# Routing steps on the Vector engine shortened, feed-forward weight loads and their waits moved later, pipeline prologue reordered

A Trainium2 kernel in raw Bass, reviewed for correctness before it was run.

## The reference

~~~python
import numpy as np
import jax
import jax.numpy as jnp
def _softmax(x, axis=-1):
    return jax.nn.softmax(x, axis=axis)
def _gelu(x):
    return jax.nn.gelu(x, approximate=True)
def _silu(x):
    return jax.nn.silu(x)
def _sigmoid(x):
    return jax.nn.sigmoid(x)
def _layernorm(x, axis=-1, eps=1e-05):
    m = jnp.mean(x, axis=axis, keepdims=True)
    v = jnp.var(x, axis=axis, keepdims=True)
    return (x - m) / jnp.sqrt(v + eps)
def _scatter_add(tgt, idx, src, axis=0):
    return tgt.at[idx].add(src)
def _segment_sum(src, seg, n):
    return jax.ops.segment_sum(src, seg, n)
kernel_name = 'mk_seq_postln_d1_jaxref_r8_0adee2'
def setup_inputs(seed: int=0):
    np.random.seed(seed)
    _w = jnp.asarray
    def _L0_attn_setup():
        import jax, jax.numpy as jnp
        import numpy as np
        B, N, EMBED, HEADS = (1, 256, 128, 16)
        HD = EMBED // HEADS
        BASE = 10000.0
        EPS = 1e-05
        def _rope(t):
            d = t.shape[-1]
            n = t.shape[-2]
            inv_freq = 1.0 / BASE ** (jnp.arange(0, d, 2, dtype=jnp.float32) / d)
            pos = jnp.arange(n, dtype=jnp.float32)
            ang = pos[:, None] * inv_freq[None, :]
            cos = jnp.concatenate([jnp.cos(ang), jnp.cos(ang)], axis=-1)
            sin = jnp.concatenate([jnp.sin(ang), jnp.sin(ang)], axis=-1)
            t1, t2 = (t[..., :d // 2], t[..., d // 2:])
            rot = jnp.concatenate([-t2, t1], axis=-1)
            return t * cos + rot * sin
        key = jax.random.key(seed)
        ks = jax.random.split(key, 7)
        s = EMBED ** (-0.5)
        return {'x': jax.random.normal(ks[0], (B, N, EMBED), dtype=jnp.float32), 'Wq': jax.random.normal(ks[1], (EMBED, EMBED), dtype=jnp.float32) * s, 'Wk': jax.random.normal(ks[2], (EMBED, EMBED), dtype=jnp.float32) * s, 'Wv': jax.random.normal(ks[3], (EMBED, EMBED), dtype=jnp.float32) * s, 'Wo': jax.random.normal(ks[4], (EMBED, EMBED), dtype=jnp.float32) * s, 'Wg1': jax.random.normal(ks[5], (EMBED, HD), dtype=jnp.float32) * s, 'Wg2': jax.random.normal(ks[6], (HD, EMBED), dtype=jnp.float32) * HD ** (-0.5), 'ln_w': jnp.ones((EMBED,), dtype=jnp.float32), 'ln_b': jnp.zeros((EMBED,), dtype=jnp.float32)}
    _L0_attn_in = _L0_attn_setup()
    def _L0_ffn_setup():
        import jax, jax.numpy as jnp
        import numpy as np
        B, S = (4, 64)
        H = 128
        I = 352
        E = 8
        K = 2
        IS = 176
        key = jax.random.key(seed)
        ks = jax.random.split(key, 8)
        def init(k, shape, fan_in):
            return (jax.random.normal(k, shape, jnp.float32) / np.sqrt(fan_in)).astype(jnp.float32)
        return {'hidden_states': jax.random.normal(ks[0], (B, S, H), jnp.float32), 'gate_w': init(ks[1], (H, E), H), 'Wg': init(ks[2], (E, H, I), H), 'Wu': init(ks[3], (E, H, I), H), 'Wd': init(ks[4], (E, I, H), I), 'Sg': init(ks[5], (H, IS), H), 'Su': init(ks[6], (H, IS), H), 'Sd': init(ks[7], (IS, H), IS)}
    _L0_ffn_in = _L0_ffn_setup()
    _d = {'L0_attn_x': _L0_attn_in['x'], 'L0_attn_Wq': _L0_attn_in['Wq'], 'L0_attn_Wk': _L0_attn_in['Wk'], 'L0_attn_Wv': _L0_attn_in['Wv'], 'L0_attn_Wo': _L0_attn_in['Wo'], 'L0_attn_Wg1': _L0_attn_in['Wg1'], 'L0_attn_Wg2': _L0_attn_in['Wg2'], 'L0_attn_ln_w': _L0_attn_in['ln_w'], 'L0_attn_ln_b': _L0_attn_in['ln_b'], 'L0_ffn_gate_w': _L0_ffn_in['gate_w'], 'L0_ffn_Wg': _L0_ffn_in['Wg'], 'L0_ffn_Wu': _L0_ffn_in['Wu'], 'L0_ffn_Wd': _L0_ffn_in['Wd'], 'L0_ffn_Sg': _L0_ffn_in['Sg'], 'L0_ffn_Su': _L0_ffn_in['Su'], 'L0_ffn_Sd': _L0_ffn_in['Sd']}
    _x0 = _d['L0_attn_x']
    _d['L0_attn_x'] = jax.random.normal(jax.random.fold_in(jax.random.key(seed), 1), (4, 1024, 128), dtype=_x0.dtype)
    del _x0
    return _d
def reference(L0_attn_x, L0_attn_Wq, L0_attn_Wk, L0_attn_Wv, L0_attn_Wo, L0_attn_Wg1, L0_attn_Wg2, L0_attn_ln_w, L0_attn_ln_b, L0_ffn_gate_w, L0_ffn_Wg, L0_ffn_Wu, L0_ffn_Wd, L0_ffn_Sg, L0_ffn_Su, L0_ffn_Sd):
    def _L0_attn_ref(x, Wq, Wk, Wv, Wo, Wg1, Wg2, ln_w, ln_b):
        import jax, jax.numpy as jnp
        import numpy as np
        B, N, EMBED, HEADS = (1, 256, 128, 16)
        HD = EMBED // HEADS
        BASE = 10000.0
        EPS = 1e-05
        def _rope(t):
            d = t.shape[-1]
            n = t.shape[-2]
            inv_freq = 1.0 / BASE ** (jnp.arange(0, d, 2, dtype=jnp.float32) / d)
            pos = jnp.arange(n, dtype=jnp.float32)
            ang = pos[:, None] * inv_freq[None, :]
            cos = jnp.concatenate([jnp.cos(ang), jnp.cos(ang)], axis=-1)
            sin = jnp.concatenate([jnp.sin(ang), jnp.sin(ang)], axis=-1)
            t1, t2 = (t[..., :d // 2], t[..., d // 2:])
            rot = jnp.concatenate([-t2, t1], axis=-1)
            return t * cos + rot * sin
        b, n, _ = x.shape
        q = jax.nn.silu(x @ Wq)
        k = jax.nn.silu(x @ Wk)
        v = x @ Wv
        split = lambda t: t.reshape(b, n, HEADS, HD).transpose(0, 2, 1, 3)
        q, k, v = (split(q), split(k), split(v))
        q = _rope(q)
        k = _rope(k)
        energy = jnp.einsum('bhnd,bhmd->bhnm', q, k)
        mask = jnp.tril(jnp.ones((n, n), dtype=energy.dtype))
        energy = energy * mask
        out = jnp.einsum('bhnm,bhmd->bhnd', energy, v)
        out = out.transpose(0, 2, 1, 3).reshape(b, n, EMBED)
        gate = jax.nn.sigmoid(x @ Wg1 @ Wg2)
        out = out * gate
        mu = out.mean(axis=-1, keepdims=True)
        var = ((out - mu) ** 2).mean(axis=-1, keepdims=True)
        out = (out - mu) / jnp.sqrt(var + EPS) * ln_w + ln_b
        return out @ Wo
    def _L0_ffn_ref(hidden_states, gate_w, Wg, Wu, Wd, Sg, Su, Sd):
        import jax, jax.numpy as jnp
        import numpy as np
        B, S = (4, 64)
        H = 128
        I = 352
        E = 8
        K = 2
        IS = 176
        b, s, h = hidden_states.shape
        x = hidden_states.reshape(-1, h)
        T = x.shape[0]
        logits = x @ gate_w
        top_v, top_i = jax.lax.top_k(logits, K)
        top_p = jax.nn.softmax(top_v, axis=-1)
        combine = jnp.zeros((T, E), x.dtype).at[jnp.arange(T)[:, None], top_i].add(top_p)
        g = jnp.einsum('th,ehi->tei', x, Wg)
        u = jnp.einsum('th,ehi->tei', x, Wu)
        d = jnp.einsum('tei,eih->teh', jax.nn.silu(g) * u, Wd)
        expert_out = jnp.einsum('te,teh->th', combine, d)
        shared = jax.nn.silu(x @ Sg) * (x @ Su) @ Sd
        return (expert_out + shared).reshape(b, s, h)
    x = L0_attn_x
    x = _layernorm(x + _L0_attn_ref(x, L0_attn_Wq, L0_attn_Wk, L0_attn_Wv, L0_attn_Wo, L0_attn_Wg1, L0_attn_Wg2, L0_attn_ln_w, L0_attn_ln_b), axis=-1)
    x = _layernorm(x + _L0_ffn_ref(x, L0_ffn_gate_w, L0_ffn_Wg, L0_ffn_Wu, L0_ffn_Wd, L0_ffn_Sg, L0_ffn_Su, L0_ffn_Sd), axis=-1)
    return x
_drawn_inputs = setup_inputs
def setup_inputs(seed=0):
    import zlib
    import numpy as np
    out = dict(_drawn_inputs(seed))
    spreads = {'L0_attn_ln_w': (1.0, 0.2), 'L0_attn_ln_b': (0.0, 0.1)}
    factors = {}
    for name, (base, spread) in spreads.items():
        noise = np.random.default_rng([zlib.crc32(name.encode()), seed]).standard_normal(out[name].shape)
        drawn = base * np.exp(spread * noise) if base else spread * noise
        out[name] = jnp.asarray(drawn.astype(out[name].dtype))
    for name, factor in factors.items():
        out[name] = (out[name] * factor).astype(out[name].dtype)
    return out
~~~

## The kernel before

This version passed the check below.

Parts that the change does not touch are left out, as marked.

~~~python
import math
from contextlib import ExitStack
import numpy as np
import concourse.bass as bass
from concourse import mybir
TOKENS, CH, HEADS, HD = 4096, 128, 16, 8
P = 128
TILES = TOKENS // P
SEQ = 1024
BATCH_TILES = SEQ // P
EPS = 1e-5
ROWS_PER_HEAD = 32
BLOCKS = 4
U = 4
EXPERTS, TOP, INNER, SHARED = 8, 2, 352, 176
IC = 3
SC = 2
SLOTS = 2 * P
REGION = TOKENS + SLOTS
SLOT_TILES = 40
DUMMY = SLOT_TILES - TOP * TOKENS // SLOTS
ROW = 132
DEST, WEIGHT = 128, 129
PEEL, TAIL, AFTER = 3, 1, 8
GROUPS = TILES // 4
FINALS, FT = 8, TILES // 8
YROWS = TOP * TOKENS + (EXPERTS + DUMMY) * SLOTS
def constants():
# ... lines 29 to 34 left out
    tab = lambda a: np.tile(a.reshape(BATCH_TILES, P, d).transpose(1, 0, 2), (1, TOKENS // SEQ, 1)).reshape(P, TILES * d)
# ... lines 36 to 39 left out
    keep = np.tile(((np.arange(TILES) + 1) % BATCH_TILES != 0).astype(f)[None, :], (P, 1))
    center = 0.5 * (np.eye(P) - 1.0 / P)
    parts = {"cos": tab(cos), "sin": tab(sin), "tri": tri, "own": own, "keep": keep, "center": center,
             "iota": np.tile(np.arange(EXPERTS)[None, :], (P, 1)),
             "first": np.tile(np.arange(EXPERTS)[None, :] * REGION, (P, 1)),
             "row": np.arange(P)[:, None],
             "small": np.tile(np.array([[CH * EPS, EPS, -0.5]]), (P, 1))}
# ... lines 47 to 61 left out
_, CONST_AT = constants()
CONST_W = sum(w for _, w in CONST_AT.values())
def build(nc, x, xT, Wqkv, Wg1T, Wg2, Wo, ln, gate_w, Wg, Wu, Wd, Sgu, Sd, consts, halves, indices, pads, out):
    f32, f16, i32, u32 = mybir.dt.float32, mybir.dt.float16, mybir.dt.int32, mybir.dt.uint32
    ALU, ACT, AX = mybir.AluOpType, mybir.ActivationFunctionType, mybir.AxisListType
    ctx = ExitStack()
    with ctx:
        sb = lambda n, s, d=f32: ctx.enter_context(nc.sbuf_tensor(n, s, d))
        ps = lambda n, s, d=f32: ctx.enter_context(nc.psum_tensor(n, s, d))
        sem = lambda n: ctx.enter_context(nc.semaphore(n))
        cst = sb("cst", [P, CONST_W])
        C = lambda k: cst[:, CONST_AT[k][0]:CONST_AT[k][0] + CONST_AT[k][1]]
# ... lines 74 to 79 left out
        wo = sb("wo", [P, P]); wos = sb("wos", [P, P]); lnbb = sb("lnbb", [P, P]); ones = sb("ones", [P, P])
        rhs2 = sb("rhs2", [P, 2 * P])
        brow = sb("brow", [P, P])
        gw = sb("gw", [P, 8]); gwh = sb("gwh", [P, 8], f16); gwl = sb("gwl", [P, 8], f16)
        x_sb = sb("x_sb", [P, TILES, P])
        x1 = sb("x1", [P, TILES, P])
        lg = sb("lg", [P, U, 8]); mx = sb("mx", [P, 2, 8]); ix = sb("ix", [P, 2, 8], u32); ef = sb("ef", [P, 2, TOP])
        oh = sb("oh", [P, 2, TOP, EXPERTS]); chosen = sb("chosen", [P, 2, EXPERTS], f16)
        gap = sb("gap", [P, U]); tw = sb("tw", [P, U])
        base = sb("base", [P, EXPERTS]); pe_ = sb("pe_", [P, 2, EXPERTS]); pr = sb("pr", [P, 2, TOP, EXPERTS]); pf = sb("pf", [P, 2, TOP])
        place = sb("place", [P, U, TOP], u32)
        pay = sb("pay", [P, U, TOP, ROW])
        ends = sb("ends", [P, EXPERTS], i32)
        cnt = sb("cnt", [P, EXPERTS]); nti = sb("nti", [P, EXPERTS], i32); ntj = sb("ntj", [P, EXPERTS], i32)
        nt = [sb(f"nt{n}", [P, EXPERTS]) for n in range(4)]
        ge = sb("ge", [P, EXPERTS]); gn = sb("gn", [P, EXPERTS]); te = sb("te", [P, 8]); tab = sb("tab", [P, 2], i32)
# ... lines 96 to 103 left out
        rows = nc.dram_tensor("rows", [(EXPERTS + 1) * REGION, ROW], f32).ap()
        ydram = nc.dram_tensor("ydram", [YROWS, P], f32).ap()
# ... lines 106 to 128 left out
        hS = em[:, :, :, :].rearrange("p a h n -> p (a h n)")[:, 0:4 * 512].rearrange("p (a c n) -> p a c n", a=2, c=2)
        sS = em[:, :, :, :].rearrange("p a h n -> p (a h n)")[:, 2048:4096].rearrange("p (a c n) -> p a c n", a=2, c=2)
        whf, wlf = wh[:, :, :, :].rearrange("p e g n -> p (e g n)"), wl[:, :, :, :].rearrange("p e g n -> p (e g n)")
        wdf = wd[:, :, :].rearrange("p e n -> p (e n)")
        wh3, wl3 = wh[:, :, :, :].rearrange("p e g n -> p (e g) n"), wl[:, :, :, :].rearrange("p e g n -> p (e g) n")
        wst3 = wst[:, :, :, :].rearrange("p e g n -> p (e g) n")
        FFN_LOADS = 16 * 9
        y1 = bass.AP(wst, offset=0, ap=[[EXPERTS * 2 * INNER, P], [P, TILES], [1, P]])
        pay16 = lambda k: pay[:, k, :, 0:P].bitcast(f16)
        def vdiag(k):
            return bass.AP(vexp, offset=k * 4 * P, ap=[[U * 4 * P, P], [P + HD, 4], [32, 4], [1, HD]])
        b_in = ps("b_in", [P, 4 * P]); b_t = ps("b_t", [P, 8, P], f16)
        b_es = ps("b_es", [P, 4, 4 * P])
# ... lines 142 to 151 left out
        rank_ps, total_ps = b_p[:, 3 * P + 8:3 * P + 16], b_p[:, 3 * P + 16:3 * P + 24]
        weights_loaded = sem("weights_loaded"); x_loaded = sem("x_loaded"); xT_loaded = [sem(f"xT_loaded{k}") for k in range(U)]
        setup_act = sem("setup_act"); setup_products = sem("setup_products"); setup_dve = sem("setup_dve"); setup_pool = sem("setup_pool")
        attended = sem("attended"); base_moved = sem("base_moved"); base_set = sem("base_set")
        choice_marked = sem("choice_marked"); cos_done = sem("cos_done"); delta_done = sem("delta_done")
        delta_kept = sem("delta_kept"); delta_masked = sem("delta_masked"); dummy_rows_stored = sem("dummy_rows_stored")
        expert_found = sem("expert_found"); expert_numbered = sem("expert_numbered")
        expert_y_done = sem("expert_y_done")
        ffn_loaded = sem("ffn_loaded"); fill_rows_stored = sem("fill_rows_stored")
        final_moments = sem("final_moments"); final_rstd = sem("final_rstd"); final_stats = sem("final_stats")
        final_var_eps = sem("final_var_eps"); first_added = sem("first_added"); gap_done = sem("gap_done")
        gap_tanh_done = sem("gap_tanh_done"); gate_tanh_done = sem("gate_tanh_done"); gated = sem("gated")
        hidden_done = sem("hidden_done")
        logits_copied = sem("logits_copied"); logits_done = sem("logits_done"); max_found = sem("max_found")
        meta_copied = sem("meta_copied"); normalised = sem("normalised"); one_hot_done = sem("one_hot_done")
        out_stored = sem("out_stored"); place_picked = sem("place_picked"); place_summed = sem("place_summed")
        projected = sem("projected"); bank_p_written = sem("bank_p_written"); qkT_copied = sem("qkT_copied")
        qk_hi_done = sem("qk_hi_done"); qk_lo_done = sem("qk_lo_done"); qk_silu_done = sem("qk_silu_done")
        qk_turned = sem("qk_turned"); rank_based = sem("rank_based")
        roped = sem("roped"); second_added = sem("second_added"); shared_added = sem("shared_added")
        shared_gate_done = sem("shared_gate_done"); shared_hidden_done = sem("shared_hidden_done"); shared_silu_done = sem("shared_silu_done")
        shared_up_done = sem("shared_up_done"); shared_y_done = sem("shared_y_done"); sin_done = sem("sin_done")
# ... lines 174 to 176 left out
        v_hi_done = sem("v_hi_done"); v_lo_done = sem("v_lo_done"); v_spread = sem("v_spread")
        weights_hi_done = sem("weights_hi_done"); weights_lo_done = sem("weights_lo_done"); weights_padded = sem("weights_padded")
        x1T_copied = sem("x1T_copied"); x1_done = sem("x1_done"); x1_hi_done = sem("x1_hi_done")
        x1_lo_done = sem("x1_lo_done"); x1_moments = sem("x1_moments")
        x1_stats = sem("x1_stats")
        x_biased = sem("x_biased"); x_summed = sem("x_summed")
        var_eps_done = sem("var_eps_done"); powers_done = sem("powers_done")
        zeroed = sem("zeroed"); odd_added = sem("odd_added"); final_recip = sem("final_recip"); x1_packed = sem("x1_packed")
        expert_up_done = [sem(f"expert_up_done{c}") for c in range(IC)]; expert_silu_done = [sem(f"expert_silu_done{c}") for c in range(IC)]
        energies_done = [sem(f"energies_done{h}") for h in range(2)]; masked = [sem(f"masked{h}") for h in range(2)]
        rows_scattered = [sem(f"rows_scattered{k}") for k in range(U)]
        slots_loaded = [sem(f"slots_loaded{k}") for k in range(U)]
        placed = [sem(f"placed{k}") for k in range(U)]; weighed = [sem(f"weighed{k}") for k in range(U)]
# ... lines 190 to 211 left out
        def _(sp):
            sp.dma_start(cst[:, :], consts).then_inc(weights_loaded, 16)
            sp.dma_start(w_in[:, 0:3 * P], Wqkv).then_inc(weights_loaded, 16)
            sp.dma_start(wo[:, :], Wo).then_inc(weights_loaded, 16)
            sp.dma_start(lnc[:, :], ln).then_inc(weights_loaded, 16)
            for k in range(U):
                sp.dma_start(xTr[:, k, :], xT[:, k * P:(k + 1) * P]).then_inc(xT_loaded[k], 16)
            for b in range(4):
                sp.dma_start(x_sb[:, 8 * b:8 * b + 8, :], x[SEQ * b:SEQ * (b + 1), :].rearrange("(t p) c -> p t c", p=P)).then_inc(x_loaded, 16)
            sp.dma_start(ind[:, :], indices).then_inc(ffn_loaded, 16)
            sp.dma_start(sst_[:, :, :], Sgu).then_inc(ffn_loaded, 16)
            sp.dma_start(wst[:, :, 0, :], Wg.rearrange("e h i -> h e i")).then_inc(ffn_loaded, 16)
            sp.dma_start(wst[:, :, 1, :], Wu.rearrange("e h i -> h e i")).then_inc(ffn_loaded, 16)
            wdv = wd[:, :, :].rearrange("p e (c h) -> p e c h", c=IC)
            for c in range(IC):
                n = min(P, INNER - c * P)
                sp.dma_start(wdv[0:n, :, c, :], Wd[:, c * P:c * P + n, :].rearrange("e i h -> i e h")).then_inc(ffn_loaded, 16)
            sp.dma_start(sd[:, 0, :], Sd[0:P, :]).then_inc(ffn_loaded, 16)
            sp.dma_start(sd[0:SHARED - P, 1, :], Sd[P:SHARED, :]).then_inc(ffn_loaded, 16)
            sp.dma_start(rows[EXPERTS * REGION:EXPERTS * REGION + DUMMY * SLOTS, :], pads[EXPERTS * SLOTS:, :]).then_inc(dummy_rows_stored, 16)
            with sp.Fori(0, TILES // U - 1) as i:
                for j in range(U):
                    sp.wait_ge(projected, U * i + j + 1)
                    sp.dma_start(xTr[:, j, :], xT[:, bass.ds((U * i + j + U) * P, P)]).then_inc(xT_loaded[j], 16)
            sp.wait_ge(table_made, 1)
            for e in range(EXPERTS // 2):
                end = sp.value_load(ends[0:1, e:e + 1], min_val=0, max_val=EXPERTS * REGION)
                sp.dma_start(rows[bass.ds(end, SLOTS), :], pads[e * SLOTS:(e + 1) * SLOTS, :]).then_inc(fill_rows_stored, 16)
            sp.wait_ge(table_made, 2)
            sp.dma_start(tabr[0:1, :], tab[:, :]).then_inc(table_loaded, 16)
            sp.wait_ge(table_loaded, 16)
            for k in range(U):
                sp.wait_ge(rows_scattered[k], 2 * 16 * (TILES // U))
            sp.wait_ge(fill_rows_stored, 16 * EXPERTS)
            sp.wait_ge(dummy_rows_stored, 16)
            def load(i, j):
                t = U * i + j
                at = sp.value_load(tabr[0:1, bass.ds(2 * t, 1)], min_val=0, max_val=EXPERTS * REGION + (DUMMY - 1) * SLOTS)
                at = sp.snap(at)
                if exists(t - U, SLOT_TILES):
                    sp.wait_ge(slots_turned, t - U + 1)
                    sp.wait_ge(meta_copied, t - U + 1)
                    sp.wait_ge(table_loaded, 16)
                sp.dma_start(xin[:, j, :, :], rows[bass.ds(at, SLOTS), :].rearrange("(b p) w -> p b w", p=P)).then_inc(slots_loaded[j], 16)
            steps(sp, load, SLOT_TILES, 0, 2, 1)
            for k in range(U):
# ... lines 258 to 262 left out
            for q in range(FINALS):
                sp.wait_ge(normalised, FT * (q + 1))
                sp.dma_start(out[q * FT * P:(q + 1) * FT * P, :].rearrange("(t p) c -> p t c", p=P), x1[:, FT * q:FT * q + FT, :]).then_inc(out_stored, 16)
            sp.wait_ge(out_stored, 16 * FINALS)
        @block.tensor
        def _(pe):
# ... lines 269 to 272 left out
            nc.tensor.matmul(b_p[:, 2 * P:3 * P], lnbb[:, :], wo[:, :], start=True, stop=True).then_inc(setup_products, 1)
            def proj(i, j, lag):
                ok, t, k, r = stage(i, j, lag)
                if not ok:
                    return
                pe.wait_ge(xT_loaded[k], 16 * (r + 1))
                if exists(t - 1):
                    pe.wait_ge(v_hi_done, t)
                nc.tensor.matmul(b_in[:, 0:3 * P], xTr[:, k, :], w_in[:, 0:3 * P], start=True, stop=True)
                nc.tensor.matmul(b_in[:, 3 * P:], w_in[:, 3 * P:], xTr[:, k, :], start=True, stop=True).then_inc(projected, 1)
            def qk_turn(i, j, lag):
                ok, t, k, r = stage(i, j, lag)
# ... lines 285 to 377 left out
            def x1_turn(i, j, lag):
                ok, t, k, r = stage(i, j, lag)
                if not ok:
                    return
                pe.wait_ge(x1_lo_done, t + 1)
                nc.tensor.transpose(x1T_ps[:, 0:P], x1hl[:, k % 2, 0, :], idh)
                return nc.tensor.transpose(x1T_ps[:, P:2 * P], x1hl[:, k % 2, 1, :], idh)
            pe.wait_ge(setup_act, 4)
            for lag in (0, 1, 2):
                proj(0, 0, lag)
            qk_turn(0, 0, 0)
            def shared_up(q):
                for c in range(SC):
                    if q:
                        pe.wait_ge(shared_hidden_done, 2 * q - 1 + c)
                    for gu in range(2):
                        bank = b_e[2 * gu + c][:, :]
                        w, wlo = sh[:, gu, c * P:(c + 1) * P], sl[:, gu, c * P:(c + 1) * P]
# ... lines 396 to 409 left out
            def shared(q):
                if q == 0:
                    pe.wait_ge(weights_hi_done, 1); pe.wait_ge(weights_lo_done, 1)
                    pe.wait_ge(weights_padded, 4); pe.wait_ge(ffn_loaded, FFN_LOADS)
                    for pair in range(2):
                        pe.wait_ge(masked[pair], TILES)
# ... lines 416 to 434 left out
            pe.wait_ge(shared_hidden_done, 2 * GROUPS); pe.wait_ge(shared_added, GROUPS)
            pe.wait_ge(weights_hi_done, 1 + EXPERTS); pe.wait_ge(weights_lo_done, 1 + EXPERTS)
            pe.wait_ge(base_moved, TILES)
            def turn(i, j, lag):
# ... lines 439 to 485 left out
        def _(act):
# ... lines 487 to 507 left out
            def gate_v(i, j, lag):
# ... lines 509 to 520 left out
                nc.scalar.activation(vh[:, k, :], b_in[:, 2 * P:3 * P], ACT.Copy).then_inc(v_hi_done, 1)
            def hi16(i, j, lag):
                ok, t, k, r = stage(i, j, lag)
                if not ok:
# ... lines 525 to 539 left out
            def x1T_copy(i, j, lag):
# ... lines 541 to 543 left out
                act.wait_ge(bank_p_written, t + 4)
                nc.scalar.activation(x1Tr[:, :, bass.ds(t * P, P)], x1T_ps.rearrange("p (a c) -> p a c", a=2), ACT.Copy).then_inc(x1T_copied, 1)
            def squares(i, j, lag):
                ok, t, k, r = stage(i, j, lag)
# ... lines 548 to 553 left out
            def logit_out(i, j, lag):
# ... lines 555 to 558 left out
                if exists(t - 2):
                    act.wait_ge(expert_found, t - 1)
                nc.scalar.activation(lg[:, k, :], lg_ps, ACT.Copy).then_inc(logits_copied, 1)
            def payload(i, j, lag):
                ok, t, k, r = stage(i, j, lag)
# ... lines 564 to 581 left out
            def split_shared():
                act.wait_ge(ffn_loaded, FFN_LOADS)
                nc.scalar.activation(sh[:, :, 0:SHARED], sst_[:, :, :], ACT.Copy).then_inc(weights_hi_done, 1)
            def split(e):
                nc.scalar.activation(wh[:, e, :, 0:INNER], wst[:, e, :, :], ACT.Copy).then_inc(weights_hi_done, 1)
            def x1hi(i, j, lag):
                ok, t, k, r = stage(i, j, lag)
                if not ok:
                    return
                act.wait_ge(x1_done, t + 1)
                if exists(t - 2):
                    act.wait_ge(bank_p_written, t + 2); act.wait_ge(x1_packed, t - 1)
                nc.scalar.activation(x1hl[:, k % 2, 0, :], x1[:, t, :], ACT.Copy).then_inc(x1_hi_done, 1)
            for lag in (0, 1, 2):
                silu_qk(0, 0, lag); gate_v(0, 0, lag)
            hi16(0, 0, 0); hi16(0, 0, 1)
            qkT_copy(0, 0, 0)
            def shared(q):
                for c in range(SC):
                    act.wait_ge(shared_gate_done, 2 * q + c + 1)
                    if q >= 2:
                        act.wait_ge(shared_hidden_done, 2 * (q - 2) + c + 1)
                    elif q == 0 and c == 0:
                        act.wait_ge(attended, TILES)
                    nc.scalar.activation(sS[:, q % 2, c, :], b_e[c][:, :], ACT.Silu).then_inc(shared_silu_done, 1)
            def body(i, j):
# ... lines 608 to 611 left out
                logit_out(i, j, -6)
                x1T_copy(i, j, -5)
                squares(i, j, -2)
                silu_qk(i, j, 3)
                qkT_copy(i, j, 1)
                payload(i, j, -5)
                if isinstance(i, int) and step == 1:
                    split_shared()
                if isinstance(i, int) and step >= TILES:
                    split(step - TILES)
                x1hi(i, j, -3)
                weights(i, j, -6)
                gate_v(i, j, 3)
# ... lines 625 to 628 left out
            for e in range(EXPERTS // 2, EXPERTS):
                end = act.value_load(ends[0:1, e:e + 1], min_val=0, max_val=EXPERTS * REGION)
                act.dma_start(rows[bass.ds(end, SLOTS), :], pads[e * SLOTS:(e + 1) * SLOTS, :]).then_inc(fill_rows_stored, 16)
            for q in range(AFTER - 1, GROUPS):
                shared(q)
            def silu(i, j):
# ... lines 635 to 639 left out
                for c in range(IC):
                    act.wait_ge(expert_up_done[c], t + 1)
                    nc.scalar.activation(sg[:, j % 2, c, :], up_banks[j % 2][c][:, 0:SLOTS], ACT.Silu).then_inc(expert_silu_done[c], 1)
            def scale(i, j, lag):
                ok, t, k, r = stage(i, j, lag, SLOT_TILES)
# ... lines 645 to 662 left out
        def _(dve):
            dve.wait_ge(weights_loaded, 128)
            nc.vector.memset(ones[:, :], 1.0).then_inc(setup_dve, 1)
            nc.vector.tensor_copy(base[:, :], C("first")).then_inc(base_set, 1)
            nc.vector.memset(wh3[:, :, INNER:], 0.0).then_inc(weights_padded, 1)
            nc.vector.memset(wl3[:, :, INNER:], 0.0).then_inc(weights_padded, 1)
            nc.vector.memset(sh[:, :, SHARED:], 0.0).then_inc(weights_padded, 1)
            nc.vector.memset(sl[:, :, SHARED:], 0.0).then_inc(weights_padded, 1)
            nc.vector.tensor_scalar(wos[:, :], wo[:, :], lnc[:, 0:1], None, ALU.mult).then_inc(setup_dve, 1)
            dve.wait_ge(setup_dve, 1)
# ... lines 673 to 711 left out
            def dmask(i, j, lag):
# ... lines 713 to 725 left out
                nc.vector.scalar_tensor_tensor(out=dm[:, j % 2, :], in0=sacc[:, j % 2, :], scalar=keep, in1=dmk[:, :],
                                               op0=ALU.mult, op1=ALU.add).then_inc(delta_masked, 1)
            def gate(i, j, lag):
                ok, t, k, r = stage(i, j, lag)
# ... lines 730 to 734 left out
                nc.vector.scalar_tensor_tensor(out=og[:, k % 2, :], in0=th[:, k, :], scalar=1.0, in1=outT,
                                               op0=ALU.add, op1=ALU.mult).then_inc(gated, 1)
            def tail(i, j, lag, part):
                ok, t, k, r = stage(i, j, lag)
                if not ok:
                    return
                k2 = k % 2
                if part == 1:
                    dve.wait_ge(powers_done, t + 1)
                    nc.vector.scalar_tensor_tensor(out=xp[:, k2, :], in0=p2[:, P:2 * P], scalar=rstd[:, k2, 0:1], in1=x_sb[:, t, :],
                                                   op0=ALU.mult, op1=ALU.add).then_inc(x_summed, 1)
                if part == 2:
                    dve.wait_ge(x_summed, t + 1)
                    nc.vector.bn_stats(st6[:, k2, :], xp[:, k2, :]).then_inc(x1_stats, 1)
                if part == 3:
                    nc.vector.bn_aggr(stat[:, 1 - k2, 1:3], st6[:, k2, :]).then_inc(x1_moments, 1)
                if part == 5:
                    dve.wait_ge(powers_done, t + 2)
                    nc.vector.tensor_scalar(x1[:, t, :], xp[:, k2, :], stat[:, 1 - k2, 1:2], rstd[:, 1 - k2, 1:2],
                                            ALU.subtract, ALU.mult).then_inc(x1_done, 1)
                if part == 6:
                    dve.wait_ge(x1_hi_done, t + 1)
                    nc.vector.tensor_tensor(x1hl[:, k2, 1, :], x1[:, t, :], x1hl[:, k2, 0, :], ALU.subtract).then_inc(x1_lo_done, 1)
            def route(i, j, lag, part):
                ok, t, k, r = stage(i, j, lag)
# ... lines 760 to 762 left out
                if part == 0:
                    dve.wait_ge(weights_loaded, 128)
                    nc.vector.max(mx[:, k2, :], lg[:, k, :]).then_inc(max_found, 1)
                if part == 1:
                    dve.wait_ge(weights_loaded, 128)
                    dve.wait_ge(max_found, t + 1)
                    nc.vector.max_index(ix[:, k2, :], mx[:, k2, :], lg[:, k, :]).then_inc(expert_found, 1)
                    if exists(t - U):
                        dve.wait_ge(weighed[k], r)
                    nc.vector.tensor_tensor(gap[:, k:k + 1], mx[:, k2, 0:1], mx[:, k2, 1:2], ALU.subtract).then_inc(gap_done, 1)
                if part == 2:
                    dve.wait_ge(expert_found, t + 1)
                    nc.vector.tensor_copy(ef[:, k2, :], ix[:, k2, 0:TOP]).then_inc(expert_numbered, 1)
                if part == 3:
                    dve.wait_ge(expert_numbered, t + 1)
                    nc.vector.tensor_tensor(oh[:, k2, :, :], C("iota").unsqueeze(1).broadcast_to([P, TOP, EXPERTS]),
                                            ef[:, k2, :].unsqueeze(2).broadcast_to([P, TOP, EXPERTS]), ALU.is_equal).then_inc(one_hot_done, 1)
                if part == 4:
                    dve.wait_ge(one_hot_done, t + 1)
                    if exists(t - 2):
                        dve.wait_ge(bank_p_written, t + 4)
                    nc.vector.tensor_tensor(chosen[:, k2, :], oh[:, k2, 0, :], oh[:, k2, 1, :], ALU.add).then_inc(choice_marked, 1)
                if part == 5:
                    dve.wait_ge(bank_p_written, t + 6)
                    if exists(t - 1):
                        dve.wait_ge(base_moved, t)
                    nc.vector.tensor_tensor(pe_[:, k2, :], rank_ps, base[:, :], ALU.add).then_inc(rank_based, 1)
                    dve.wait_ge(rank_based, t + 1)
                    nc.vector.tensor_tensor(base[:, :], total_ps, base[:, :], ALU.add).then_inc(base_moved, 1)
                if part == 6:
                    dve.wait_ge(rank_based, t + 1)
                    nc.vector.tensor_tensor(pr[:, k2, :, :], oh[:, k2, :, :], pe_[:, k2, :].unsqueeze(1).broadcast_to([P, TOP, EXPERTS]),
                                            ALU.mult).then_inc(place_picked, 1)
                if part == 7:
                    dve.wait_ge(place_picked, t + 1)
                    nc.vector.tensor_reduce(pf[:, k2, :], pr[:, k2, :, :], AX.X, ALU.add).then_inc(place_summed, 1)
                if part == 8:
                    dve.wait_ge(place_summed, t + 1)
                    if exists(t - U):
                        dve.wait_ge(rows_scattered[k], 32 * r)
                    nc.vector.tensor_copy(place[:, k, :], pf[:, k2, :])
                    nc.vector.tensor_copy(pay[:, k, :, DEST:DEST + 1].bitcast(i32), ind[:, bass.ds(TOP * t, TOP)].unsqueeze(2)).then_inc(placed[k], 1)
            for lag in (0, 1):
                rope_cos(0, 0, lag); rope_add(0, 0, lag); rope_lo(0, 0, lag)
            rope_cos(0, 0, 2)
            dve.wait_ge(ffn_loaded, FFN_LOADS)
            dve.wait_ge(x_loaded, 64); dve.wait_ge(setup_act, 4)
            def shared_add(q):
                dve.wait_ge(shared_y_done, q + 1)
                dve.wait_ge(x1_hi_done, 4 * q + 4)
                xq = x1[:, 4 * q:4 * q + 4, :].rearrange("p t c -> p (t c)")
                nc.vector.tensor_tensor(xq, shared_y[q % 2], xq, ALU.add).then_inc(shared_added, 1)
            def shared(q):
                if q == 0:
# ... lines 817 to 825 left out
            def table():
# ... lines 827 to 830 left out
                dve.wait_ge(base_moved, TILES)
                nc.vector.tensor_copy(ends[:, :], base[:, :]).then_inc(table_made, 1)
                chain(nc.vector.tensor_tensor(cnt[:, :], base[:, :], C("first"), ALU.subtract))
                chain(nc.vector.tensor_scalar(nti[:, :], cnt[:, :], float(SLOTS - 1), None, ALU.add))
# ... lines 835 to 851 left out
            def body(i, j):
# ... lines 853 to 873 left out
                route(i, j, -6, 1)
                if exists(step - 2):
                    dve.wait_ge(x1_stats, step - 1)
                gate(i, j, -1)
                tail(i, j, -2, 3)
                route(i, j, -7, 8)
                route(i, j, -6, 2)
                route(i, j, -6, 3)
                route(i, j, -6, 4)
                if exists(step - 7) and not exists(step - 6):
                    table()
                if beside(i, j) is not None:
                    shared(beside(i, j))
# ... lines 887 to 919 left out
            for q in range(FINALS):
                a, b = FT * q, FT * (q + 1)
                if q % 2:
                    dve.wait_ge(results_loaded[q], 32)
                    nc.vector.tensor_tensor(x1[:, a:b, :], x1[:, a:b, :], y0[:, a:b, :], ALU.add).then_inc(odd_added, 1)
                    dve.wait_ge(odd_added, q // 2 + 1)
                else:
                    dve.wait_ge(first_added, q // 2 + 1)
                nc.vector.tensor_tensor(x1[:, a:b, :], x1[:, a:b, :], y1[:, a:b, :], ALU.add).then_inc(second_added, 1)
                dve.wait_ge(second_added, q + 1)
                for t in range(a, b):
# ... lines 931 to 938 left out
        def _(pool):
# ... lines 940 to 946 left out
            nc.gpsimd.memset(stat[:, :, :], 1.0).then_inc(setup_pool, 1)
            pool.wait_ge(weights_loaded, 128)
            def rope_sin(i, j, lag):
                ok, t, k, r = stage(i, j, lag)
                if not ok:
                    return
                pool.wait_ge(qk_silu_done, t + 1)
                if exists(t - U):
                    pool.wait_ge(roped, t - U + 1)
                sin = cst[:, bass.ds(CONST_AT["sin"][0] + t * HD, HD)].rearrange("p (s d) -> p s d", s=2).unsqueeze(1).broadcast_to([P, 2 * HEADS, 2, HD // 2])
                swapped = bass.AP(qk, offset=k * 2 * P + HD // 2, ap=[[U * 2 * P, P], [HD, 2 * HEADS], [-(HD // 2), 2], [1, HD // 2]])
                ins = nc.gpsimd.tensor_tensor(rs[:, k, :].rearrange("p (h s d) -> p h s d", s=2, d=HD // 2), swapped, sin, ALU.mult)
                ins.then_inc(sin_done, 1)
            def v16(i, j, lag):
# ... lines 961 to 963 left out
                v4 = lambda a: a[:, k, :].rearrange("p (b h d) -> p h b d", b=4, h=4)
                pool.wait_ge(v_hi_done, t + 1)
                nc.gpsimd.tensor_tensor(v4(vl), vdiag(k), v4(vh), ALU.subtract).then_inc(v_lo_done, 1)
            def st(i, j, lag, part):
                ok, t, k, r = stage(i, j, lag)
                if not ok:
# ... lines 970 to 972 left out
                if part == 0:
                    pool.wait_ge(delta_masked, t + 1)
                    if exists(t - 1):
                        pool.wait_ge(state_added, t); pool.wait_ge(state_lo_done, t + 1)
                    nc.gpsimd.tensor_tensor(sacc[:, n, :], before, dm[:, o, :], ALU.add).then_inc(state_added, 1)
                if part == 1:
                    if exists(t - 3):
                        pool.wait_ge(attended, t - 2)
                    nc.gpsimd.tensor_tensor(shi[:, slot, :], before, dm[:, o, :], ALU.add).then_inc(state_hi_done, 1)
                if part == 2:
                    pool.wait_ge(state_hi_done, t + 1)
                    nc.gpsimd.tensor_tensor(slo[:, slot, :], sacc[:, n, :], shi[:, slot, :], ALU.subtract).then_inc(state_lo_done, 1)
            def powers(i, j):
# ... lines 986 to 988 left out
                if exists(step - 2):
                    pool.wait_ge(squares_summed, step - 1)
                if exists(step - 3):
                    pool.wait_ge(x1_moments, step - 2)
                small = C("small")
                nc.gpsimd.tensor_tensor(ve[:, :], bass.AP(stat, offset=3 * (j % 2), ap=[[6, P], [2, 2]]), small[:, 0:2], ALU.add).then_inc(var_eps_done, 1)
                pool.wait_ge(var_eps_done, step - 1)
                nc.gpsimd.tensor_tensor(rstd[:, j % 2, :], ve[:, :], small[:, 2:3].broadcast_to([P, 2]), ALU.pow).then_inc(powers_done, 1)
            for lag in (0, 1, 2):
                rope_sin(0, 0, lag)
            v16(0, 0, 0)
            pool.wait_ge(x_loaded, 64)
            pool.wait_ge(setup_act, 4)
            pool.wait_ge(ffn_loaded, FFN_LOADS)
            def scatter(i, j, lag, c):
                ok, t, k, r = stage(i, j, lag)
                if not ok:
                    return
                pool.wait_ge(ffn_loaded, FFN_LOADS)
                nc.gpsimd.indirect_dma_start(out=rows, out_offset=bass.IndirectOffsetOnAxis(ap=place[:, k, c:c + 1], axis=0),
                                             in_=pay[:, k, c, :], in_offset=None).then_inc(rows_scattered[k], 16)
            def bias(i, j):
                xq = x_sb[:, bass.ds(U * i, U), :]
                nc.gpsimd.tensor_tensor(xq, xq, brow[:, :].unsqueeze(1).broadcast_to([P, U, P]), ALU.add).then_inc(x_biased, 1)
            def split_shared():
                pool.wait_ge(weights_hi_done, 1)
                nc.gpsimd.tensor_tensor(sl[:, :, 0:SHARED], sst_[:, :, :], sh[:, :, 0:SHARED], ALU.subtract).then_inc(weights_lo_done, 1)
            def split(e):
                pool.wait_ge(weights_hi_done, e + 2)
                nc.gpsimd.tensor_tensor(wl[:, e, :, 0:INNER], wst[:, e, :, :], wh[:, e, :, 0:INNER], ALU.subtract).then_inc(weights_lo_done, 1)
            def body(i, j):
                step = U * i + j
                ok, t, k, r = stage(i, j, -8)
                if ok:
                    pool.wait_ge(placed[k], r + 1); pool.wait_ge(weighed[k], r + 1)
                v16(i, j, 1)
                scatter(i, j, -8, 0)
                powers(i, j)
                scatter(i, j, -8, 1)
                for part in range(3):
                    st(i, j, 0, part)
                rope_sin(i, j, 3)
                if j == 0 and exists(step):
                    bias(i, j)
                if isinstance(i, int) and step == 2:
                    split_shared()
                if isinstance(i, int) and step >= TILES:
                    split(step - TILES)
            steps(pool, body, TILES, AFTER, PEEL, TAIL)
            with pool.Fori(1, SLOT_TILES // U + 1) as n:
                for j in range(U):
                    pool.wait_ge(table_made, 1); pool.wait_ge(yscaled[j], n)
                    for b in range(2):
                        nc.gpsimd.indirect_dma_start(out=ydram, out_offset=bass.IndirectOffsetOnAxis(ap=meta[:, j, b, 0:1].bitcast(u32), axis=0),
                                                     in_=yb[:, j, b, :], in_offset=None).then_inc(y_scattered[j], 16)
            def inverse_deviation(q):
                cols, small = slice(FT * q, FT * q + FT), C("small")
                pool.wait_ge(final_moments, FT * (q + 1))
                nc.gpsimd.tensor_tensor(fve[:, cols], fmv[:, cols, 1], small[:, 1:2].broadcast_to([P, FT]), ALU.add).then_inc(final_var_eps, 1)
                pool.wait_ge(final_var_eps, q + 1)
                nc.gpsimd.tensor_tensor(frs[:, cols], fve[:, cols], small[:, 2:3].broadcast_to([P, FT]), ALU.pow).then_inc(final_recip, 1)
            for q in range(0, FINALS, 2):
                a, b = FT * q, FT * (q + 1)
                pool.wait_ge(results_loaded[q], 32)
                nc.gpsimd.tensor_tensor(x1[:, a:b, :], x1[:, a:b, :], y0[:, a:b, :], ALU.add).then_inc(first_added, 1)
                for done in range(max(q - 2, 0), q):
                    inverse_deviation(done)
            inverse_deviation(FINALS - 2)
            inverse_deviation(FINALS - 1)
def kernel(**inputs):
# ... lines 1059 to 1072 left out
    for name, array in data.items():
        array = _np.ascontiguousarray(array)
        arrays["in_" + name] = array
        args[name] = nc.dram_tensor("in_" + name, array.shape, _mybir.dt.from_np(array.dtype), kind="ExternalInput").ap()
    out = nc.dram_tensor("out_0", (TOKENS, CH), _mybir.dt.float32, kind="ExternalOutput").ap()
# ... lines 1078 to 1081 left out
~~~

## The change

The routing chain drops two small Vector instructions per tile. The one-hot compare reads the uint32 indices directly, and the place reduction writes its uint32 result without an intermediate copy. The index table gets its own semaphore, and the large feed-forward weight loads are interleaved with the first xT refills, so attention no longer waits for weights it does not use. The shared-weight split moves to steps 28 and 29, and the prologue turns tile 0 before it projects tile 2.

~~~diff
--- before.py
+++ after.py
@@ -82,12 +82,12 @@
         brow = sb("brow", [P, P])
         gw = sb("gw", [P, 8]); gwh = sb("gwh", [P, 8], f16); gwl = sb("gwl", [P, 8], f16)
         x_sb = sb("x_sb", [P, TILES, P])
         x1 = sb("x1", [P, TILES, P])
-        lg = sb("lg", [P, U, 8]); mx = sb("mx", [P, 2, 8]); ix = sb("ix", [P, 2, 8], u32); ef = sb("ef", [P, 2, TOP])
+        lg = sb("lg", [P, U, 8]); mx = sb("mx", [P, 2, 8]); ix = sb("ix", [P, 2, 8], u32)
         oh = sb("oh", [P, 2, TOP, EXPERTS]); chosen = sb("chosen", [P, 2, EXPERTS], f16)
         gap = sb("gap", [P, U]); tw = sb("tw", [P, U])
-        base = sb("base", [P, EXPERTS]); pe_ = sb("pe_", [P, 2, EXPERTS]); pr = sb("pr", [P, 2, TOP, EXPERTS]); pf = sb("pf", [P, 2, TOP])
+        base = sb("base", [P, EXPERTS]); pe_ = sb("pe_", [P, 2, EXPERTS]); pr = sb("pr", [P, 2, TOP, EXPERTS])
         place = sb("place", [P, U, TOP], u32)
         pay = sb("pay", [P, U, TOP, ROW])
         ends = sb("ends", [P, EXPERTS], i32)
         cnt = sb("cnt", [P, EXPERTS]); nti = sb("nti", [P, EXPERTS], i32); ntj = sb("ntj", [P, EXPERTS], i32)
@@ -131,9 +131,9 @@
         whf, wlf = wh[:, :, :, :].rearrange("p e g n -> p (e g n)"), wl[:, :, :, :].rearrange("p e g n -> p (e g n)")
         wdf = wd[:, :, :].rearrange("p e n -> p (e n)")
         wh3, wl3 = wh[:, :, :, :].rearrange("p e g n -> p (e g) n"), wl[:, :, :, :].rearrange("p e g n -> p (e g) n")
         wst3 = wst[:, :, :, :].rearrange("p e g n -> p (e g) n")
-        FFN_LOADS = 16 * 9
+        FFN_LOADS = 16 * 8
         y1 = bass.AP(wst, offset=0, ap=[[EXPERTS * 2 * INNER, P], [P, TILES], [1, P]])
         pay16 = lambda k: pay[:, k, :, 0:P].bitcast(f16)
         def vdiag(k):
             return bass.AP(vexp, offset=k * 4 * P, ap=[[U * 4 * P, P], [P + HD, 4], [32, 4], [1, HD]])
@@ -154,18 +154,18 @@
         setup_act = sem("setup_act"); setup_products = sem("setup_products"); setup_dve = sem("setup_dve"); setup_pool = sem("setup_pool")
         attended = sem("attended"); base_moved = sem("base_moved"); base_set = sem("base_set")
         choice_marked = sem("choice_marked"); cos_done = sem("cos_done"); delta_done = sem("delta_done")
         delta_kept = sem("delta_kept"); delta_masked = sem("delta_masked"); dummy_rows_stored = sem("dummy_rows_stored")
-        expert_found = sem("expert_found"); expert_numbered = sem("expert_numbered")
+        expert_found = sem("expert_found")
         expert_y_done = sem("expert_y_done")
         ffn_loaded = sem("ffn_loaded"); fill_rows_stored = sem("fill_rows_stored")
         final_moments = sem("final_moments"); final_rstd = sem("final_rstd"); final_stats = sem("final_stats")
         final_var_eps = sem("final_var_eps"); first_added = sem("first_added"); gap_done = sem("gap_done")
         gap_tanh_done = sem("gap_tanh_done"); gate_tanh_done = sem("gate_tanh_done"); gated = sem("gated")
         hidden_done = sem("hidden_done")
         logits_copied = sem("logits_copied"); logits_done = sem("logits_done"); max_found = sem("max_found")
         meta_copied = sem("meta_copied"); normalised = sem("normalised"); one_hot_done = sem("one_hot_done")
-        out_stored = sem("out_stored"); place_picked = sem("place_picked"); place_summed = sem("place_summed")
+        out_stored = sem("out_stored"); place_picked = sem("place_picked")
         projected = sem("projected"); bank_p_written = sem("bank_p_written"); qkT_copied = sem("qkT_copied")
         qk_hi_done = sem("qk_hi_done"); qk_lo_done = sem("qk_lo_done"); qk_silu_done = sem("qk_silu_done")
         qk_turned = sem("qk_turned"); rank_based = sem("rank_based")
         roped = sem("roped"); second_added = sem("second_added"); shared_added = sem("shared_added")
@@ -179,9 +179,9 @@
         x1T_copied = sem("x1T_copied"); x1_done = sem("x1_done"); x1_hi_done = sem("x1_hi_done")
         x1_lo_done = sem("x1_lo_done"); x1_moments = sem("x1_moments")
         x1_stats = sem("x1_stats")
         x_biased = sem("x_biased"); x_summed = sem("x_summed")
-        var_eps_done = sem("var_eps_done"); powers_done = sem("powers_done")
+        indices_loaded = sem("indices_loaded"); var_eps_done = sem("var_eps_done"); powers_done = sem("powers_done")
         zeroed = sem("zeroed"); odd_added = sem("odd_added"); final_recip = sem("final_recip"); x1_packed = sem("x1_packed")
         expert_up_done = [sem(f"expert_up_done{c}") for c in range(IC)]; expert_silu_done = [sem(f"expert_silu_done{c}") for c in range(IC)]
         energies_done = [sem(f"energies_done{h}") for h in range(2)]; masked = [sem(f"masked{h}") for h in range(2)]
         rows_scattered = [sem(f"rows_scattered{k}") for k in range(U)]
@@ -215,25 +215,30 @@
             sp.dma_start(wo[:, :], Wo).then_inc(weights_loaded, 16)
             sp.dma_start(lnc[:, :], ln).then_inc(weights_loaded, 16)
             for k in range(U):
                 sp.dma_start(xTr[:, k, :], xT[:, k * P:(k + 1) * P]).then_inc(xT_loaded[k], 16)
+            sp.dma_start(ind[:, :], indices).then_inc(indices_loaded, 16)
             for b in range(4):
                 sp.dma_start(x_sb[:, 8 * b:8 * b + 8, :], x[SEQ * b:SEQ * (b + 1), :].rearrange("(t p) c -> p t c", p=P)).then_inc(x_loaded, 16)
-            sp.dma_start(ind[:, :], indices).then_inc(ffn_loaded, 16)
+            sp.dma_start(rows[EXPERTS * REGION:EXPERTS * REGION + DUMMY * SLOTS, :], pads[EXPERTS * SLOTS:, :]).then_inc(dummy_rows_stored, 16)
+            wdv = wd[:, :, :].rearrange("p e (c h) -> p e c h", c=IC)
+            def load_xT(i):
+                for j in range(U):
+                    sp.wait_ge(projected, U * i + j + 1)
+                    sp.dma_start(xTr[:, j, :], xT[:, bass.ds((U * i + j + U) * P, P)]).then_inc(xT_loaded[j], 16)
+            load_xT(0)
             sp.dma_start(sst_[:, :, :], Sgu).then_inc(ffn_loaded, 16)
             sp.dma_start(wst[:, :, 0, :], Wg.rearrange("e h i -> h e i")).then_inc(ffn_loaded, 16)
+            load_xT(1)
             sp.dma_start(wst[:, :, 1, :], Wu.rearrange("e h i -> h e i")).then_inc(ffn_loaded, 16)
-            wdv = wd[:, :, :].rearrange("p e (c h) -> p e c h", c=IC)
+            sp.dma_start(sd[:, 0, :], Sd[0:P, :]).then_inc(ffn_loaded, 16)
+            sp.dma_start(sd[0:SHARED - P, 1, :], Sd[P:SHARED, :]).then_inc(ffn_loaded, 16)
+            load_xT(2)
             for c in range(IC):
                 n = min(P, INNER - c * P)
                 sp.dma_start(wdv[0:n, :, c, :], Wd[:, c * P:c * P + n, :].rearrange("e i h -> i e h")).then_inc(ffn_loaded, 16)
-            sp.dma_start(sd[:, 0, :], Sd[0:P, :]).then_inc(ffn_loaded, 16)
-            sp.dma_start(sd[0:SHARED - P, 1, :], Sd[P:SHARED, :]).then_inc(ffn_loaded, 16)
-            sp.dma_start(rows[EXPERTS * REGION:EXPERTS * REGION + DUMMY * SLOTS, :], pads[EXPERTS * SLOTS:, :]).then_inc(dummy_rows_stored, 16)
-            with sp.Fori(0, TILES // U - 1) as i:
-                for j in range(U):
-                    sp.wait_ge(projected, U * i + j + 1)
-                    sp.dma_start(xTr[:, j, :], xT[:, bass.ds((U * i + j + U) * P, P)]).then_inc(xT_loaded[j], 16)
+            with sp.Fori(3, TILES // U - 1) as i:
+                load_xT(i)
             sp.wait_ge(table_made, 1)
             for e in range(EXPERTS // 2):
                 end = sp.value_load(ends[0:1, e:e + 1], min_val=0, max_val=EXPERTS * REGION)
                 sp.dma_start(rows[bass.ds(end, SLOTS), :], pads[e * SLOTS:(e + 1) * SLOTS, :]).then_inc(fill_rows_stored, 16)
@@ -382,11 +387,11 @@
                 pe.wait_ge(x1_lo_done, t + 1)
                 nc.tensor.transpose(x1T_ps[:, 0:P], x1hl[:, k % 2, 0, :], idh)
                 return nc.tensor.transpose(x1T_ps[:, P:2 * P], x1hl[:, k % 2, 1, :], idh)
             pe.wait_ge(setup_act, 4)
-            for lag in (0, 1, 2):
-                proj(0, 0, lag)
+            proj(0, 0, 0); proj(0, 0, 1)
             qk_turn(0, 0, 0)
+            proj(0, 0, 2)
             def shared_up(q):
                 for c in range(SC):
                     if q:
                         pe.wait_ge(shared_hidden_done, 2 * q - 1 + c)
@@ -591,12 +596,14 @@
                 act.wait_ge(x1_done, t + 1)
                 if exists(t - 2):
                     act.wait_ge(bank_p_written, t + 2); act.wait_ge(x1_packed, t - 1)
                 nc.scalar.activation(x1hl[:, k % 2, 0, :], x1[:, t, :], ACT.Copy).then_inc(x1_hi_done, 1)
-            for lag in (0, 1, 2):
-                silu_qk(0, 0, lag); gate_v(0, 0, lag)
-            hi16(0, 0, 0); hi16(0, 0, 1)
+            silu_qk(0, 0, 0); gate_v(0, 0, 0)
+            hi16(0, 0, 0)
+            silu_qk(0, 0, 1); gate_v(0, 0, 1)
             qkT_copy(0, 0, 0)
+            hi16(0, 0, 1)
+            silu_qk(0, 0, 2); gate_v(0, 0, 2)
             def shared(q):
                 for c in range(SC):
                     act.wait_ge(shared_gate_done, 2 * q + c + 1)
                     if q >= 2:
@@ -614,9 +621,9 @@
                 squares(i, j, -2)
                 silu_qk(i, j, 3)
                 qkT_copy(i, j, 1)
                 payload(i, j, -5)
-                if isinstance(i, int) and step == 1:
+                if isinstance(i, int) and step == TILES - 4:
                     split_shared()
                 if isinstance(i, int) and step >= TILES:
                     split(step - TILES)
                 x1hi(i, j, -3)
@@ -769,15 +776,12 @@
                     nc.vector.max_index(ix[:, k2, :], mx[:, k2, :], lg[:, k, :]).then_inc(expert_found, 1)
                     if exists(t - U):
                         dve.wait_ge(weighed[k], r)
                     nc.vector.tensor_tensor(gap[:, k:k + 1], mx[:, k2, 0:1], mx[:, k2, 1:2], ALU.subtract).then_inc(gap_done, 1)
-                if part == 2:
+                if part == 3:
                     dve.wait_ge(expert_found, t + 1)
-                    nc.vector.tensor_copy(ef[:, k2, :], ix[:, k2, 0:TOP]).then_inc(expert_numbered, 1)
-                if part == 3:
-                    dve.wait_ge(expert_numbered, t + 1)
                     nc.vector.tensor_tensor(oh[:, k2, :, :], C("iota").unsqueeze(1).broadcast_to([P, TOP, EXPERTS]),
-                                            ef[:, k2, :].unsqueeze(2).broadcast_to([P, TOP, EXPERTS]), ALU.is_equal).then_inc(one_hot_done, 1)
+                                            ix[:, k2, 0:TOP].unsqueeze(2).broadcast_to([P, TOP, EXPERTS]), ALU.is_equal).then_inc(one_hot_done, 1)
                 if part == 4:
                     dve.wait_ge(one_hot_done, t + 1)
                     if exists(t - 2):
                         dve.wait_ge(bank_p_written, t + 4)
@@ -794,20 +798,18 @@
                     nc.vector.tensor_tensor(pr[:, k2, :, :], oh[:, k2, :, :], pe_[:, k2, :].unsqueeze(1).broadcast_to([P, TOP, EXPERTS]),
                                             ALU.mult).then_inc(place_picked, 1)
                 if part == 7:
                     dve.wait_ge(place_picked, t + 1)
-                    nc.vector.tensor_reduce(pf[:, k2, :], pr[:, k2, :, :], AX.X, ALU.add).then_inc(place_summed, 1)
-                if part == 8:
-                    dve.wait_ge(place_summed, t + 1)
                     if exists(t - U):
                         dve.wait_ge(rows_scattered[k], 32 * r)
-                    nc.vector.tensor_copy(place[:, k, :], pf[:, k2, :])
+                    with nc.allow_low_precision("whole numbers below 2^24, exact in either type"):
+                        nc.vector.tensor_reduce(place[:, k, :], pr[:, k2, :, :], AX.X, ALU.add)
+                if part == 8:
                     nc.vector.tensor_copy(pay[:, k, :, DEST:DEST + 1].bitcast(i32), ind[:, bass.ds(TOP * t, TOP)].unsqueeze(2)).then_inc(placed[k], 1)
             for lag in (0, 1):
                 rope_cos(0, 0, lag); rope_add(0, 0, lag); rope_lo(0, 0, lag)
             rope_cos(0, 0, 2)
-            dve.wait_ge(ffn_loaded, FFN_LOADS)
-            dve.wait_ge(x_loaded, 64); dve.wait_ge(setup_act, 4)
+            dve.wait_ge(indices_loaded, 16)
             def shared_add(q):
                 dve.wait_ge(shared_y_done, q + 1)
                 dve.wait_ge(x1_hi_done, 4 * q + 4)
                 xq = x1[:, 4 * q:4 * q + 4, :].rearrange("p t c -> p (t c)")
@@ -876,9 +878,8 @@
                     dve.wait_ge(x1_stats, step - 1)
                 gate(i, j, -1)
                 tail(i, j, -2, 3)
                 route(i, j, -7, 8)
-                route(i, j, -6, 2)
                 route(i, j, -6, 3)
                 route(i, j, -6, 4)
                 if exists(step - 7) and not exists(step - 6):
                     table()
@@ -996,19 +997,18 @@
                 nc.gpsimd.tensor_tensor(rstd[:, j % 2, :], ve[:, :], small[:, 2:3].broadcast_to([P, 2]), ALU.pow).then_inc(powers_done, 1)
             for lag in (0, 1, 2):
                 rope_sin(0, 0, lag)
             v16(0, 0, 0)
-            pool.wait_ge(x_loaded, 64)
-            pool.wait_ge(setup_act, 4)
-            pool.wait_ge(ffn_loaded, FFN_LOADS)
             def scatter(i, j, lag, c):
                 ok, t, k, r = stage(i, j, lag)
                 if not ok:
                     return
-                pool.wait_ge(ffn_loaded, FFN_LOADS)
+                pool.wait_ge(x_loaded, 64)
                 nc.gpsimd.indirect_dma_start(out=rows, out_offset=bass.IndirectOffsetOnAxis(ap=place[:, k, c:c + 1], axis=0),
                                              in_=pay[:, k, c, :], in_offset=None).then_inc(rows_scattered[k], 16)
             def bias(i, j):
+                if isinstance(i, int) and i == 0:
+                    pool.wait_ge(x_loaded, 64); pool.wait_ge(setup_act, 4)
                 xq = x_sb[:, bass.ds(U * i, U), :]
                 nc.gpsimd.tensor_tensor(xq, xq, brow[:, :].unsqueeze(1).broadcast_to([P, U, P]), ALU.add).then_inc(x_biased, 1)
             def split_shared():
                 pool.wait_ge(weights_hi_done, 1)
@@ -1029,9 +1029,9 @@
                     st(i, j, 0, part)
                 rope_sin(i, j, 3)
                 if j == 0 and exists(step):
                     bias(i, j)
-                if isinstance(i, int) and step == 2:
+                if isinstance(i, int) and step == TILES - 3:
                     split_shared()
                 if isinstance(i, int) and step >= TILES:
                     split(step - TILES)
             steps(pool, body, TILES, AFTER, PEEL, TAIL)
~~~

## The check

The check is the build for the chip, then a run in the instruction-level simulator with its race detector on. The run must end, and the outputs must be finite and agree with the reference within bounds. The ways it can end:

A. it passes
B. a data race: two accesses to the same memory (SBUF, PSUM or DRAM) that nothing orders, a PSUM bank conflict among them
C. a semaphore race: a wait that different increments can meet, or an increment or clear that is not ordered with a wait and can change what the wait sees
D. deadlock or hang: instructions wait on each other for ever, whether the build finds the cycle, the simulator stops, or the run times out
E. NaN or inf turns up in an output or on the way
F. wrong values: finite, but they differ from the reference by more than the check allows
G. a read of memory that was never written or still holds another tile's data, or an access out of bounds
H. the build refuses the kernel: no space, an operand or instruction that the hardware rules do not allow, or a check of the builder such as low-precision accumulation
I. the chip stops the program with an error

## The review, before the run

**SP order and deadlock (highest risk).** SP now blocks in `load_xT(0)`, `load_xT(1)` and `load_xT(2)` before it issues all the weights. The last of these needs `projected` to reach 12. With projection three steps ahead, that is PE body step 8.
- Nothing visible in steps 0 to 8 waits on `ffn_loaded` any more. The Vector and Pool waits before the loop are gone, and `scatter` now waits on `x_loaded`, 64.
- The ACT wait moved with `split_shared` to step 28.
- The x tiles, `ind` and the first four xT tiles are issued before the first blocking wait.
- Tiles 4 to 15 come from the three calls and 16 to 31 from `Fori(3, TILES // U - 1)`, the same set as before.
- Each refill still waits for its slot's projection.

**Counts.** `ffn_loaded` receives sst_, two wst, two sd and three wd loads. That is eight loads, so 128 = `16 * 8`. All visible waits ask for the full total, so sharing the semaphore among loads in flight is safe. `indices_loaded` gets 16 and is waited at 16. `x_loaded` still totals 64.

**Does the moved split run?** It needs an integer `i` at steps 28 and 29, which are i = 7. A lead of three makes steps 29 to 31 run off the end, so i = 7 must be unrolled, which agrees with TAIL = 1. ACT raises `weights_hi_done` to 1 at step 28 and Pool consumes it at 29. `split(e)` starts at step 32, so its `e + 2` counts still hold.

**Prologue.**
- ACT runs silu/gate 0, hi 0, silu/gate 1, copy 0, hi 1, silu/gate 2. PE runs proj 0, proj 1, turn 0, proj 2.
- hi 0 needs only rope 0. Turn 0 follows rope_lo 0, copy 0 follows turn 0, and hi 1 needs rope 1.
- proj 2 needs `v_hi_done` 2, given by gate 1, which precedes copy 0. There is no cycle.
- Pool's `rope_sin` for tile 2 waits for silu 2, and nothing earlier needs Pool beyond it.
- `b_in` reuse is still guarded by `pe.wait_ge(v_hi_done, t)`, and `b_t` is a separate bank.

**Removed Vector waits.**
- `x_sb` is read after `powers_done`, t + 1, which Pool produces at step t + 2. That is after `bias` waited for `x_loaded` at step 0 and after the group's bias add.
- `setup_act` 4 reaches Vector through PE, `projected` and `qk_silu_done`. Pool waits for it directly before it reads `brow`.
- Pool's reads of `sst_` and `wst` follow `weights_hi_done`, which ACT raises after `ffn_loaded`.

**Routing buffers.**
- `ix` is read after `expert_found`, t + 1. Its slot is rewritten two tiles later, after `one_hot_done` has been waited for.
- `place[:, k, :]` is now written in part 7, behind `place_picked` and `rows_scattered[k], 32 * r`. The same wait covers the later write of the DEST column in part 8.
- The reduction carries no increment. The following copy raises `placed[k]`, and the old unsignalled `place` copy relied on the same engine order.
- `pr` is rewritten two tiles later, after waits on later Vector instructions.
- The scatter of tile t − 4 is issued at Pool step t + 4, and Vector asks for it around step t + 7, so the moved wait cannot close a loop.

**Dtypes and numerics.** The Trainium skill's page on VectorE gives fp32 internal compute, with integer operands converted and exact below 2^24. Expert numbers are at most 7 and places are below 8 × 4352 = 34816. One product per reduced row is nonzero, so the uint32 result is exact. `allow_low_precision` covers the builder's check on the reduction.

**Initialisation and names.** Visible uses of `ef`, `pf`, `expert_numbered` and `place_summed` are all gone. The pad memsets of `sh` and `sl` touch columns disjoint from the split.

The place deserving the least trust is SP's blocking `load_xT(2)` ahead of the wd loads, because an early `ffn_loaded` wait in an omitted line would hang. The mixed float/uint32 compare comes second. No visible line supports either failure.

A 86%, B 3%, C 1%, D 4%, E 0.5%, F 2%, G 1%, H 2%, I 0.5%

Forecast: A.

## The result

The version passed the check.

## Which parts matter

Each of these was run through the same check:

- the change without its part at lines 229 to 599 (from `sp.dma_start(sd[:, 0, :], Sd[0:P, :]).then_inc(ffn_loaded, 16)`) of the kernel before: failed with a data race ("RaceCondition: Single-core race (core 0) / WRITE(sd) without proper synchronization with prior op WRITE(sd) that updates ffn_loaded to 64, but this WRITE only waited on ffn_loaded >= 32. Both are SDMA packets (numbered per (queue, engine) ring, over the whole run, in the order their producers registered them): prior is packets on HWDGE queue of SP (qSPDynamicHW) engines 0,1,2,3,4,5,6,7,8,9,10,11,12,13,14,15 (#25 on engine 0); current is packets on HWDGE queue of SP (qSPDynamicHW) engines 0,1,2,3,4,5,6,7,8,9,10,11,12,13,14,15 (#34 on engine 0): same ring ")
- the change without its part at lines 808 to 1002 (from `dve.wait_ge(ffn_loaded, FFN_LOADS)`) of the kernel before: deadlocked ("DeadlockException: Deadlock detected! / simulate(): machine quiescent with 12 timeline(s) still parked — deadlock: /   core 0 I-4466: parked on SemWait { wait: SyncWait { sync_type: semaphore, id: 149, ant_name: Some("roped"), wait_mode: sem_ge_imm, wait_value: Some(3), wait_reg: None }, receive_overhead_ns: 8 }")

## Why

The riskiest part is SP, which now blocks between weight loads. In code order SP runs `load_xT(0)`, the `sst_` load and one `wst` load, `load_xT(1)`, the other `wst` load and two `sd` loads, `load_xT(2)`, then three `wd` loads. The last call waits for `projected` up to 4 × 2 + 3 + 1 = 12. Until it finishes, `ffn_loaded` can hold at most 5 × 16 = 80, and no early work may ask for 128.

The second run shows that this matters. It restores `dve.wait_ge(ffn_loaded, FFN_LOADS)` and, on Pool, `pool.wait_ge(ffn_loaded, FFN_LOADS)`, both before the loops. Vector's prologue does `rope_add` for tiles 0 and 1 only, so `roped` stops at 2 when Vector reaches its wait. SP comes to its last loads only after `load_xT(2)`. Vector thus waits for SP's later loads, and SP waits for projections that need Vector's later work. The tool reports a timeline parked on `roped` at 3. The printed text does not say which engine that is or which `projected` wait holds SP.

The run restored the `x_loaded` and `setup_act` waits too. The code points to `ffn_loaded`, since the x loads precede SP's first blocking wait. Whether the Vector wait or the Pool wait alone would hang was not run.

The counts fit the new order. One `sst_`, two `wst`, two `sd` and three `wd` loads make eight, so `FFN_LOADS = 16 * 8` is met exactly. Leaving it at `16 * 9` would ask for 144 and hang (not run). The index load now raises `indices_loaded` to 16, which Vector waits for.

The moved loads must exist once. The first run kept the new `sd` loads and restored the old ones as well. The detector found two writes of `sd`. The prior one raised `ffn_loaded` to 64, which is the fourth load in the new order, but the later write had waited only for 32. The Trainium skill's page "DMA: Bandwidth & Descriptors" says that the same engine and queue do not order two DMAs. That run also restored the full `Fori`, the dummy-row load and the old PE and ACT prologues, but it stopped at `sd`. It therefore does not show what the prologue order does by itself.

The refills cover each tile once. Three calls load tiles 4 to 15, and `Fori(3, TILES // U - 1)` takes i = 3 to 6, which loads 16 to 31.

The moved `split_shared` must be emitted at an integer `i`. If it were lost, `weights_hi_done` would end at 8, while PE waits for `1 + EXPERTS`, which is 9. The passing run shows that it is emitted on ACT, and the matching wait on `weights_lo_done` shows the same for Pool.

The removed Vector waits are covered. `x_sb` is read after `powers_done`, t + 1. Pool raises that at step t + 2, after its bias for the tile's group, and the first bias follows `pool.wait_ge(x_loaded, 64); pool.wait_ge(setup_act, 4)`.

In routing, `ix` is read after `expert_found`, t + 1. The new writer of `place` waits for `place_picked` and for `rows_scattered[k], 32 * r`. Had that second wait stayed in part 8, nothing printed would have kept part 7 from overwriting offsets while a scatter still used them (not run). Expert numbers and places are whole numbers far below 2^24, and the passing run accepts both the mixed compare and the uint32 reduction.

The evidence does not separate the routing edits from the prologue edits. Neither group was left out in a run of its own.

## On a chip

The pass does not show that the chip's mixed float and uint32 compare or its uint32 reduction output behave the same; the VectorE skill page supports them only in general, by fp32 compute with converted integers exact below 2^24. The `place` write has no increment of its own and relies on the later `placed[k]` increment from the same engine; the PSUM page calls the Vector queue strict FIFO, but no chip run is shown. Nothing shown says whether the new load order is faster.

## The review in hindsight

The forecast was right. The deciding step was the first one: it placed SP's blocking calls in order, worked out that `projected` must reach 12, and checked that "The Vector and Pool waits before the loop are gone". The second run supports this: with those waits back, together with the `x_loaded` and `setup_act` waits beside them, the kernel deadlocked. The count of eight loads was the other necessary step.

The review closed the split question by reasoning from a lead of three and TAIL = 1 with `steps` left out. PE's wait for `weights_hi_done` at `1 + EXPERTS` gives a second argument: with a lost split `weights_hi_done` would stop at 8, short of that wait. The review did not use it, but its conclusion stands. It named its least trusted place correctly as the wait for `load_xT(2)` ahead of the `wd` loads. No real flaw shows.

## What to carry to other kernels

When a DMA issuer starts to wait on compute between loads, list the loads still behind each wait and find every engine that asks for the full total. Any such request made before the compute the issuer waits for can close a cycle, as the second run shows. When a load is moved, check that the old copy is gone and that the total matches: two DMAs into one buffer are not ordered by being on the same queue, and the first run raced on that.
